# A change to a kernel

A Trainium2 kernel in raw Bass. Each change is traced through the code before it is run; then its result is given, and at the end why.

## The inputs

The reference program's inputs, by name, type and shape:

~~~text
x: float32 [2, 1024, 256]
ctx_768: float32 [2, 77, 192]
L0_attn_W_in: float32 [2064, 256]
L0_attn_b_in: float32 [2064]
L0_attn_in_ln_w: float32 [256]
L0_attn_in_ln_b: float32 [256]
L0_attn_W_out: float32 [256, 512]
L0_attn_out_ln_w: float32 [256]
L0_attn_out_ln_b: float32 [256]
L0_attn_smear_factor: float32 [16]
L0_attn_log_scale: float32 [16]
L0_xattn_Wq: float32 [256, 1024]
L0_xattn_Wk: float32 [192, 1024]
L0_xattn_Wv: float32 [192, 1024]
L0_xattn_Wout: float32 [1024, 256]
L0_xattn_bout: float32 [256]
L0_ffn_gate_w: bfloat16 [32, 256]
L0_ffn_bias: float32 [32]
L0_ffn_W1: bfloat16 [32, 256, 128]
L0_ffn_W3: bfloat16 [32, 256, 128]
L0_ffn_W2: bfloat16 [32, 128, 256]
L0_ffn_sw1: bfloat16 [128, 256]
L0_ffn_sw3: bfloat16 [128, 256]
L0_ffn_sw2: bfloat16 [256, 128]
L1_attn_Wq: float32 [256, 1024]
L1_attn_Wk: float32 [256, 256]
L1_attn_Wv: float32 [256, 256]
L1_attn_Wo: float32 [1024, 256]
L1_xattn_Wq: float32 [256, 256]
L1_xattn_bq: float32 [256]
L1_xattn_Wkv: float32 [512, 192]
L1_xattn_bkv: float32 [512]
L1_xattn_Wo: float32 [256, 256]
L1_xattn_bo: float32 [256]
L1_ffn_Ws1: float32 [256, 128]
L1_ffn_Ws2: float32 [128, 256]
L1_ffn_W1: float32 [8, 256, 128]
L1_ffn_W2: float32 [8, 128, 256]
L1_ffn_Wr: float32 [256, 8]
L2_attn_Wq: float32 [256, 256]
L2_attn_Wk: float32 [256, 256]
L2_attn_Wv: float32 [256, 256]
L2_attn_Wo: float32 [256, 256]
L2_xattn_Wq: float32 [256, 256]
L2_xattn_Wk: float32 [256, 192]
L2_xattn_Wv: float32 [256, 192]
L2_xattn_Wo: float32 [256, 256]
L2_xattn_bo: float32 [256]
L2_ffn_prototypes: float32 [32, 256]
L2_ffn_B: float32 [32, 16, 256]
L2_ffn_A: float32 [32, 256, 16]
L2_ffn_bias: float32 [32, 256]
L2_ffn_temp: float32 []
L3_attn_W_dq: float32 [128, 256]
L3_attn_W_uq: float32 [256, 128]
L3_attn_W_dkv: float32 [128, 256]
L3_attn_W_uk: float32 [256, 128]
L3_attn_W_uv: float32 [256, 128]
L3_attn_W_o: float32 [256, 256]
L3_xattn_g_x: float32 [256]
L3_xattn_b_x: float32 [256]
L3_xattn_g_c: float32 [192]
L3_xattn_b_c: float32 [192]
L3_xattn_Wq: float32 [256, 1024]
L3_xattn_Wk: float32 [192, 1024]
L3_xattn_Wv: float32 [192, 1024]
L3_xattn_Wo: float32 [1024, 256]
L3_ffn_ln_scale: float32 [256]
L3_ffn_ln_bias: float32 [256]
L3_ffn_attn_w: float32 [256, 256]
L3_ffn_attn_b: float32 [256]
L3_ffn_gate_w: float32 [8, 256]
L3_ffn_w1: float32 [8, 256, 1024]
L3_ffn_b1: float32 [8, 1024]
L3_ffn_w2: float32 [8, 1024, 256]
L3_ffn_b2: float32 [8, 256]
L3_ffn_next_w: float32 [256, 256]
L3_ffn_next_b: float32 [256]
~~~

## The kernel

This version passes the check below. Parts that the changes do not touch are left out, as marked.

~~~python
from contextlib import ExitStack, contextmanager
import concourse.bass as bass
from concourse import mybir
F32 = mybir.dt.float32
U32 = mybir.dt.uint32
BF16 = mybir.dt.bfloat16
ALU = mybir.AluOpType
ACT = mybir.ActivationFunctionType
AX = mybir.AxisListType
P = 128
D = 256
DC = D // P
# ... lines 13 to 45 left out
    def wait(self, at=None):
# ... lines 47 to 228 left out
def causal_units(dh):
    per = min(TB, 512 // dh)
# ... lines 231 to 241 left out
def cross_units(dh, keys, n_blocks):
# ... lines 243 to 255 left out
def attention(k, name, units, heads, dk, dh, qt, kt, v_all, o_all, kv_of=1, n_keys=N, key_rows=P):
# ... lines 257 to 260 left out
    U = len(units)
# ... lines 262 to 265 left out
    before = [sum(len(u.turns) for u in units[:i]) for i in range(U + 1)]
    G = before[-1]
    OG = units[-1].group + 1
    per = units[0].per
    with Phase(k, name) as ph:
# ... lines 271 to 273 left out
        vs = ph.sb("v", [key_rows, HB, nblk, dh]) if small else None
# ... lines 275 to 282 left out
        S = [k.ps[:, 0:2, :].rearrange("p b c -> p (b c)"), k.ps[:, 2:4, :].rearrange("p b c -> p (b c)")]
        TP = [k.ps[:, 4, :], k.ps[:, 5, :]]
        O = [k.ps[:, 6, :], k.ps[:, 7, :]]
        steps = [(p, u) for p in range(HB) for u in range(U)]
        W = HB * U
        def groups_before(n):
            return (n // U) * G + before[n % U]
        with nc.Block() as block:
            @block.sync
            def _(sp):
                with times(sp, turns) as t:
                    base = t * W
                    for p in range(HB):
                        sp.wait_ge(ph.s["values"], base + (p + 1) * U)
# ... lines 297 to 305 left out
            def _(pool):
                if not small:
                    return
                with times(pool, turns) as t:
                    for p in range(HB):
                        kh = t * HB + p if kv_of == 1 else (t * HB) // kv_of
                        pool.wait_ge(ph.s["values"], t * W + (p + 1) * U)
                        pool.sem_inc(ph.s["passed"], 1)
                        pool.tensor_copy(vs[:, p, :, :], v_all[0:key_rows, :, ds(kh * dh, dh)]).then_inc(v_ready[p], 1)
            @block.tensor
            def _(pe):
                pe.sem_inc(ph.s["values"], W)
                with times(pe, turns) as t:
                    base = t * W
                    def scores(n):
# ... lines 321 to 326 left out
                        s = S[n % 2]
# ... lines 328 to 346 left out
                    def values(n):
# ... lines 348 to 355 left out
                        for j, blocks in enumerate(u.values):
                            o = O[og % 2][:, (u.slot + j) * dh:(u.slot + j + 1) * dh]
# ... lines 358 to 370 left out
            def _(act):
                act.sem_inc(ph.s["exps"], 2)
                with times(act, turns) as t:
                    base = t * W
                    for n, (p, i) in enumerate(steps):
# ... lines 376 to 381 left out
                        for j, c0, c1 in u.exps:
                            ins = act.activation(probs[:, n % 2, c0:c1], S[n % 2][:, c0:c1], ACT.Exp,
# ... lines 384 to 386 left out
            def _(dve):
                dve.sem_inc(ph.s["moved"], 2)
                dve.sem_inc(ph.s["normed"], 2)
                with times(dve, turns) as t:
                    base = t * W
                    def maximum(n):
# ... lines 393 to 395 left out
                        if cross:
                            w = u.maxima[0][1]
                            src = S[n % 2][:, 0:GT * u.step].rearrange("p (j c) -> p j c", j=GT)[:, :, 0:w]
                            ins = dve.tensor_reduce(nmax[:, n % 2, 0:GT], src, AX.X, ALU.max, negate=True)
                        else:
                            ins = dve.tensor_reduce(nmax[:, n % 2, 0:1], S[n % 2][:, 0:u.maxima[0][1]], AX.X, ALU.max, negate=True)
# ... lines 402 to 412 left out
                    def norm(n):
# ... lines 414 to 423 left out
                        src = O[og % 2][:, 0:per * dh].rearrange("p (t d) -> p t d", d=dh)
                        h = t * HB + p
                        dst = o_all[:, tile0:tile0 + per, ds(h * dh, dh)]
                        dve.tensor_tensor(dst, src, rsum[:, og % 2, :, None].to_broadcast([P, per, dh]), ALU.mult).then_inc(ph.s["normed"], 1)
# ... lines 428 to 436 left out
class Stack:
    def __init__(self, dh, q_parts, k_parts, rows, max_rows, m0, m_row, m_chunk, q_fill=1.0):
        self.dh, self.q_parts, self.k_parts, self.rows, self.max_rows = dh, q_parts, k_parts, rows, max_rows
# ... lines 440 to 444 left out
QC = 512
# ... lines 446 to 457 left out
class Plan:
    def __init__(self, steps, key_rows, n_keys, lead, invert_at, spread_at):
# ... lines 460 to 462 left out
        self.first_unit = [sum(len(st.units) for st in steps[:s]) for s in range(len(steps) + 1)]
# ... lines 464 to 467 left out
    def lay(self, PR, C, ones):
        S = len(self.steps)
# ... lines 470 to 473 left out
        before = [add(it) for s in range(self.lead) for it in self.maxima(s)]
        for s, st in enumerate(self.steps):
            todo = self.maxima(s + self.lead) if s + self.lead < S else []
# ... lines 477 to 482 left out
            for n in range(self.first_unit[s], self.first_unit[s + 1]):
# ... lines 484 to 495 left out
        rest = [add(("spread", s, 0)) for s in range(S - self.spread_at, S)]
# ... lines 497 to 517 left out
class FirstSlot:
    def __init__(self, k, name, keep, plan, G, stack, q, kk, kv_of=1, q_pos=None, k_pos=None, side=None):
        self.plan, self.G, self.stack, self.q, self.kk, self.kv_of, self.q_pos, self.k_pos = plan, G, stack, q, kk, kv_of, q_pos, k_pos
# ... lines 521 to 523 left out
        self.ks = keep.enter_context(k.nc.sbuf_tensor(f"{name}_ks0", [P, self.KH, C, plan.n_keys], F16, **where))
# ... lines 525 to 529 left out
        pool.wait_ge(self.s["filled"], 1)
        pool.memset(self.qs[stack.m0:stack.m_row + 2, stack.m_chunk, :, :, :], stack.q_fill).then_inc(self.s["filled"], 1)
        pool.wait_ge(self.s["filled"], 2)
    def queries(self, sp):
        dh, G = self.stack.dh, self.G
        sp.wait_ge(self.s["filled"], 2)
        sp.sem_inc(self.s["loading"], 1)
        for c, r0, part in self.stack.q_parts:
            rows = self.q[part][0:G * dh].rearrange("(h d) n -> d h n", d=dh)
            for g in range(self.GB):
                sp.dma_start(self.qs[r0:r0 + dh, c, g, :, :], rows[:, :, g * QC:(g + 1) * QC]).then_inc(self.s["loaded"], 16)
    def keys(self, sp):
        dh = self.stack.dh
        sp.sem_inc(self.s["loading"], 1)
        for c, r0, part in self.stack.k_parts:
            rows = self.kk[part][0:self.KH * dh].rearrange("(h d) n -> d h n", d=dh)
            sp.dma_start(self.ks[r0:r0 + dh, :, c, :], rows[:, :, 0:self.plan.n_keys]).then_inc(self.s["loaded"], 16)
    def places(self, sp):
        sp.sem_inc(self.s["loading"], 1)
        for g in range(self.GB):
            rows = self.q_pos[0:self.G, :, g * QC:(g + 1) * QC]
            sp.dma_start(self.qs[99:102, 0, g, :, :], rows.rearrange("h r n -> r h n")).then_inc(self.s["loaded"], 16)
        sp.dma_start(self.ks[96:99, :, 0, :], self.k_pos[0:self.G, :, 0:T].rearrange("h r n -> r h n")).then_inc(self.s["loaded"], 16)
def packed_attention(k, name, plan, G, stack, q, kk, v_all, o_t, kv_of=1, q_pos=None, k_pos=None, gate=None, split=False, scratch=None, first=None):
    nc = k.nc
    dh = stack.dh
    MR = P // G
    own_sums = dh < MR
    C = len(stack.rows)
    R = stack.m_row
    GQ = QC // P
    KR = plan.key_rows
    KH = G if kv_of == 1 else 1
    steps, units = plan.steps, plan.units
    S, U = len(steps), len(units)
    PR = G // 2
    GB = T // QC
    LEAD, INV, SPR = plan.lead, plan.invert_at, plan.spread_at
    pairs = not own_sums and G == 2
    SR = P // 4
    SLOTS = 5 if split else 4 if pairs else 3
    LAG = 2 if split else 0
    FULL = 3
    def by_dve(n):
        return False
    def lows(n):
        return sum(not by_dve(m) for m in range(n + 1)), sum(by_dve(m) for m in range(n + 1))
    LOADS = LEAD // 2 + 2
    OWN = 1 if first else 0
    KEEP = SPR + 1
    RAW = SPR + 2
    TBS = S // 2
    YC = G * QC // P
    n_ld = len(stack.q_parts) * GB + len(stack.k_parts) + (GB + 1 if q_pos is not None else 0)
    items, before, beside, rest = plan.lay(PR, C, not own_sums)
    turned_at = {s: a + 1 for a, (what, s, i) in enumerate(items) if what == "turn"}
    spread_of = {s: a + 1 for a, (what, s, i) in enumerate(items) if what == "spread"}
    def parts_of(s):
# ... lines 588 to 595 stand in the diff
        adds.append(adds[-1] + PR + (units[n][1].off != units[n - 1][1].off))
    with Phase(k, name) as ph:
        qs = [first.qs if first and i == 0 else ph.sb(f"qs{i}", [P, C, GB, G, QC], F16) for i in range(LOADS)]
        ks = [first.ks if first and i == 0 else ph.sb(f"ks{i}", [P, KH, C, plan.n_keys], F16) for i in range(LOADS)]
        if first:
            ph.sems.extend(first.sems)
        in_scratch = FULL * G * QC
        probs = scratch[:, 0:in_scratch].rearrange("p (f g q) -> p f g q", g=G, q=QC) if split else ph.sb("probs", [P, SLOTS, G, QC])
        ph_hi, ph_lo = (ph.sb(n, [P, SLOTS, G, QC], F16) if split else None for n in ("p_hi", "p_lo"))
        v_hi, v_lo = (ph.sb(n, [P] + list(v_all.shape[1:]), F16) if split else None for n in ("v_hi", "v_lo"))
        nmax = ph.sb("nmax", [P, LEAD, 2, G, GQ])
        masked = wide_mask = None
        if in_reduce:
            masked, wide_mask = ph.sb("masked", [P, 3 if own_sums else 2, QC], BF16), ph.sb("wide_mask", [P, QC], BF16)
        mh, ml = ph.sb("mh", [G * GQ, LEAD, P], F16), ph.sb("ml", [G * GQ, LEAD, P], F16)
        o_raw = ph.sb("o_raw", [P, RAW, QC])
        both = ph.sb("both", [P, G, QC]) if paired else None
        sums = None if own_sums else scratch[:, in_scratch:in_scratch + 2 * QC].rearrange("p (i q) -> p i q", q=QC) if split else ph.sb("sums", [P, 2, QC])
        ones = None if own_sums else ph.sb("ones", [P, SR], F16 if split else F32)
        y_col, r_col = ph.sb("y_col", [P, 2, KEEP, YC]), ph.sb("r_col", [P, KEEP, YC])
        r_parts = ph.sb("r_parts", [P, 2, KEEP, YC], F16)
        r_row = ph.sb("r_row", [P, KEEP, QC], F16)
        spread = ph.sb("spread", [P, P], F16)
        ph.sems_of("cleared zeroed k_filled q_filled a_done maxed merged split b_done exps values evac recips inverted loading gated c_ld joined v_upper v_lower low_pool low_dve mask_ready added totaled")
        ld = [ph.sem(f"ld{i}") for i in range(LOADS)]
        m_ld = [ph.sem(f"m_ld{i}") for i in range(LEAD)]
        y_ld = [ph.sem(f"y_ld{i}") for i in range(KEEP)]
        r_ld = [ph.sem(f"r_ld{i}") for i in range(KEEP)]
        SA = [k.ps[:, i, :] for i in ((0, 1, 7) if own_sums else (0, 1))]
        NSA = len(SA)
        SB = [k.ps[0:KR, 2 + 2 * i:4 + 2 * i, :] for i in range(2)]
        X = [k.ps[:, 6, :], k.ps[:, 6, :]]
        Y = k.ps[:, 7, :]
        NX = 1
        s_ = ph.s
        EV = 1 if own_sums else 2
        n_clear = 1 if own_sums else 2
        with nc.Block() as block:
            @block.sync
            def _(sp):
                def load(tb):
                    st = steps[2 * tb]
                    slot = tb % LOADS
                    if tb >= LOADS:
                        sp.wait_ge(s_["b_done"], PR * plan.first_unit[2 * (tb - LOADS) + 2])
                    else:
                        sp.wait_ge(s_["k_filled"], slot + 1 - OWN)
                        sp.wait_ge(s_["q_filled"], slot + 1 - OWN)
                    h0, b = st.heads[0], st.batch
                    sp.sem_inc(s_["loading"], 1)
                    hk = h0 // kv_of
                    for c, r0, part in stack.q_parts:
                        rows = q[part][h0 * dh:(h0 + G) * dh].rearrange("(h d) n -> d h n", d=dh)
                        for g in range(GB):
                            sp.dma_start(qs[slot][r0:r0 + dh, c, g, :, :], rows[:, :, b * T + g * QC:b * T + (g + 1) * QC]).then_inc(ld[slot], 16)
                    for c, r0, part in stack.k_parts:
                        rows = kk[part][hk * dh:(hk + KH) * dh].rearrange("(h d) n -> d h n", d=dh)
                        sp.dma_start(ks[slot][r0:r0 + dh, :, c, :], rows[:, :, b * plan.n_keys:(b + 1) * plan.n_keys]).then_inc(ld[slot], 16)
                    if q_pos is not None:
                        for g in range(GB):
                            rows = q_pos[h0:h0 + G, :, b * T + g * QC:b * T + (g + 1) * QC]
                            sp.dma_start(qs[slot][99:102, 0, g, :, :], rows.rearrange("h r n -> r h n")).then_inc(ld[slot], 16)
                        sp.dma_start(ks[slot][96:99, :, 0, :], k_pos[h0:h0 + G, :, b * T:(b + 1) * T].rearrange("h r n -> r h n")).then_inc(ld[slot], 16)
                def maximum_rows(s):
                    st = steps[s]
                    sp.wait_ge(s_["maxed"], turned_at[s])
                    for i, m in enumerate((mh, ml)):
                        sp.dma_start(qs[(s // 2) % LOADS][R + i:R + i + 1, stack.m_chunk, st.q0 // QC, :, :], m[:, s % LEAD, :]).then_inc(m_ld[s % LEAD], 16)
                sp.dma_start(spread[:], k.a["c_spread"][0 if G == 4 else 1]).then_inc(s_["c_ld"], 16)
                for tb in range(OWN, min(LOADS, TBS)):
# ... lines 666 to 687 stand in the diff
            def _(pool):
                for i in range(OWN, LOADS):
                    pool.memset(ks[i][stack.m0:R + 2, :, stack.m_chunk, :], 1.0).then_inc(s_["k_filled"], 1)
                    pool.wait_ge(s_["k_filled"], i + 1 - OWN)
                    pool.memset(qs[i][stack.m0:R + 2, stack.m_chunk, :, :, :], stack.q_fill).then_inc(s_["q_filled"], 1)
                    pool.wait_ge(s_["q_filled"], i + 1 - OWN)
                pool.memset(r_row[:], 0.0).then_inc(s_["cleared"], 1)
                if not own_sums:
                    pool.wait_ge(s_["cleared"], 1)
                    pool.memset(ones[:], 1.0).then_inc(s_["cleared"], 1)
                pool.wait_ge(s_["cleared"], n_clear)
                if split:
                    pool.wait_ge(s_["v_upper"], 1)
                    pool.tensor_tensor(v_lo[:], v_all[:], v_hi[:], ALU.subtract).then_inc(s_["v_lower"], 1)
                    for n, (s, u) in enumerate(units):
                        w = QC - u.off
                        if not by_dve(n):
                            pool.wait_ge(s_["exps"], n + 1)
                            pool.tensor_tensor(ph_lo[:, n % SLOTS, :, 0:w], probs[:, n % FULL, :, 0:w], ph_hi[:, n % SLOTS, :, 0:w], ALU.subtract).then_inc(s_["low_pool"], 1)
                    return
                def gated(s):
                    st = steps[s]
                    pool.wait_ge(s_["evac"], EV * s + 1)
                    b0 = st.batch * T + st.q0
                    raw = o_raw[:, s % RAW, :]
                    pool.tensor_tensor(raw, raw, gate[:, st.turn, b0:b0 + QC], ALU.mult).then_inc(s_["gated"], 1)
                if paired:
                    for n in range(1, U, 2):
                        s, u = units[n]
                        d = u.off - units[n - 1][1].off
                        a_, b_ = probs[:, (n - 1) % SLOTS, :, :], probs[:, n % SLOTS, :, :]
                        w = QC - u.off
                        if n >= 2:
                            pool.wait_ge(s_["totaled"], n // 2)
                        pool.wait_ge(s_["exps"], PR * n)
                        if d:
                            pool.tensor_copy(both[:, :, 0:d], a_[:, :, 0:d]).then_inc(s_["added"], 1)
                        for pr in range(PR):
                            heads = slice(2 * pr, 2 * pr + 2)
                            pool.wait_ge(s_["exps"], PR * n + pr + 1)
                            pool.tensor_tensor(both[:, heads, d:d + w], a_[:, heads, d:d + w], b_[:, heads, 0:w], ALU.add).then_inc(s_["added"], 1)
                        if s and n == plan.first_unit[s] + 1:
# ... lines 730 to 736 stand in the diff
                        if own_sums:
                            pool.dma_start(y_col[:, 0, s % KEEP, :], o_raw[dh:P:MR, s % RAW, :]).then_inc(y_ld[s % KEEP], 16)
                        for half in range(0 if own_sums else parts_of(s)):
                            pool.dma_start(y_col[:, half, s % KEEP, :], sums[half * G * SR:(half + 1) * G * SR:SR, s % 2, :]).then_inc(y_ld[s % KEEP], 16)
                        if gate is not None:
                            b0 = st.batch * T + st.q0
                            raw = o_raw[:, s % RAW, :]
                            pool.tensor_tensor(raw, raw, gate[:, st.turn, b0:b0 + QC], ALU.mult).then_inc(s_["gated"], 1)
                    s = n - INV + 1
                    if s >= 0:
                        pool.wait_ge(s_["recips"], s + 1)
                        for x in range(2):
                            pool.dma_start(r_row[x * G:(x + 1) * G, s % KEEP, :], r_parts[:, x, s % KEEP, :]).then_inc(r_ld[s % KEEP], 16)
            @block.tensor
            def _(pe):
                def item(a):
                    what, s, i = items[a]
                    st = steps[s]
                    slot = (s // 2) % LOADS
                    sa = SA[a % NSA]
                    if what == "max":
                        if i == 0 and s % 2 == 0:
                            if first and s == 0:
                                pe.wait_ge(first.s["loaded"], 16 * n_ld)
                            else:
                                pe.wait_ge(ld[slot], 16 * n_ld * (s // 2 // LOADS + (0 if first and slot == 0 else 1)))
                        if a >= NSA:
                            pe.wait_ge(s_["maxed"], a - NSA + 1)
                        f = st.firsts[i]
                        for j in range(f.n):
                            col = j * f.step
                            q0 = (f.tile + j) * P
                            ins = pe.matmul(sa[:, col:col + f.w], qs[slot][0:stack.max_rows, 0, st.q0 // QC, f.p, q0:q0 + P],
                                            ks[slot][0:stack.max_rows, f.p if KH > 1 else 0, 0, f.key:f.key + f.w], start=True, stop=in_reduce or not f.masked)
                        if f.masked and not in_reduce:
                            ins = pe.matmul(sa[:, f.w - P:f.w], k.ident_b[:], k.mask[:], start=False, stop=True)
                    elif what == "turn":
                        pe.wait_ge(s_["maxed"], a)
                        if st.merge:
                            pe.wait_ge(s_["merged"], plan.merges[s + 1])
                        ins = pe.transpose(sa[0:G * GQ, 0:P], nmax[:, s % LEAD, 0, :, :].rearrange("p g t -> p (g t)"), k.ident[:])
                    else:
                        pe.wait_ge(s_["maxed"], a - NSA + 1)
                        pe.wait_ge(r_ld[s % KEEP], 32 * (s // KEEP + 1))
                        if s == 0:
                            pe.wait_ge(s_["cleared"], n_clear)
                            pe.wait_ge(s_["c_ld"], 16)
                        ins = pe.matmul(sa, spread[:], r_row[:, s % KEEP, :], start=True, stop=True)
                    ins.then_inc(s_["a_done"], 1)
                def scores(n, pr):
                    s, u = units[n]
                    st = steps[s]
                    slot = (s // 2) % LOADS
                    if u.first and pr == 0:
                        pe.wait_ge(m_ld[s % LEAD], 32 * (s // LEAD + 1))
                    w = QC - u.off
                    x = n * PR + pr
                    if x >= 2:
                        pe.wait_ge(s_["exps"], x - 1)
                    for half in range(2):
                        p = 2 * pr + half
                        for d, r in enumerate(stack.rows):
                            ins = pe.matmul(SB[x % 2][:, half, 0:w], ks[slot][0:r, p if KH > 1 else 0, d, u.key:u.key + KR],
# ... lines 800 to 803 left out
                def values(n):
                    s, u = units[n]
                    w = QC - u.off
                    if split:
# ... lines 808 to 816 left out
                        for t, (v, p_part) in enumerate(terms):
                            for p, h in enumerate(steps[s].heads):
                                ins = pe.matmul(X[0][p * MR:(p + 1) * MR, u.off:QC], v[:, u.vb, (h // kv_of) * MR:(h // kv_of + 1) * MR], p_part[:, n % SLOTS, p, 0:w],
# ... lines 820 to 822 left out
                    if u.first and s >= NX:
                        pe.wait_ge(s_["evac"], EV * (s - 1) + 1 if paired else EV * (s - NX + 1))
                    for p, h in enumerate(steps[s].heads):
                        v = v_all[:, u.vb, (h // kv_of) * MR:(h // kv_of + 1) * MR]
                        ins = pe.matmul(X[s % 2][p * MR:(p + 1) * MR, u.off:QC], v, probs[:, n % SLOTS, p, 0:w], start=u.first, stop=u.last)
                    if own_sums or paired:
                        ins.then_inc(s_["values"], 1)
                def pair_totals(n):
                    s, u = units[n - 1]
                    pe.wait_ge(s_["added"], adds[n // 2 + 1])
                    if n == 1:
                        pe.wait_ge(s_["cleared"], n_clear)
# ... lines 835 to 839 left out
                def totals(n):
                    s, u = units[n]
                    if n == 0:
                        pe.wait_ge(s_["cleared"], n_clear)
# ... lines 844 to 852 left out
                    n0 = plan.first_unit[s]
                    halves = parts_of(s)
                    if (n - n0) % halves < halves - 1:
                        return
                    for m in range(n - halves + 1, n + 1):
                        u, w = units[m][1], QC - units[m][1].off
                        half = (m - n0) % halves
                        for p in range(G):
                            r0 = (half * G + p) * SR
                            ins = pe.matmul(Y[r0:r0 + SR, u.off:QC], ones[:], probs[:, m % SLOTS, p, 0:w], start=m - n0 < halves, stop=u.last or m + halves >= plan.first_unit[s + 1])
                        ins.then_inc(s_["values"], 1)
                for a in before:
                    item(a)
                for pr in range(PR):
                    scores(0, pr)
                for n in range(U):
                    for pr in range(PR):
                        if n + 1 < U:
                            scores(n + 1, pr)
                        for a in beside[n][pr]:
                            item(a)
                    done = range(n, n + 1)
                    if split:
                        done = range(n - LAG - 1, n - LAG + 1) if n % 2 and n > LAG else ()
                    for m in done:
                        values(m)
                    for a in beside[n][PR]:
                        item(a)
                    for m in done if not own_sums and not paired else ():
                        totals(m)
                    if paired and n % 2 == 0 and n:
                        pair_totals(n - 1)
                    for a in beside[n][PR + 1]:
                        item(a)
                for n in range(U - LAG, U):
                    values(n)
                    totals(n)
                if paired:
                    pair_totals(U - 1)
                for a in rest:
                    item(a)
            @block.scalar
            def _(act):
                def evacuate(s):
                    act.wait_ge(s_["values"], plan.first_unit[s + 1])
                    if s >= RAW:
                        act.wait_ge(s_["maxed"], spread_of[s - RAW])
                    act.activation(o_raw[:, s % RAW, :], X[s % 2], ACT.Copy).then_inc(s_["evac"], 1)
                    if not paired:
                        evacuate_sums(s)
                def evacuate_sums(s):
                    if not own_sums:
                        if paired:
                            act.wait_ge(s_["totaled"], plan.first_unit[s + 1] // 2)
                        if s >= 2:
                            act.wait_ge(y_ld[(s - 2) % KEEP], y_full[s - 2])
                        act.activation(sums[:, s % 2, :], Y, ACT.Copy).then_inc(s_["evac"], 1)
                if KR < P:
                    act.wait_ge(s_["zeroed"], 1)
                if split:
                    act.activation(v_hi[:], v_all[:], ACT.Copy).then_inc(s_["v_upper"], 1)
# ... lines 914 to 920 stand in the diff
                        if n >= FULL:
                            lows_pool, lows_dve = lows(n - FULL)
                            if by_dve(n - FULL):
                                act.wait_ge(s_["low_dve"], lows_dve)
                            else:
                                act.wait_ge(s_["low_pool"], lows_pool)
                        act.wait_ge(s_["b_done"], n + 1)
                        act.activation(ph_hi[:, n % SLOTS, :, 0:w], SB[n % 2][:, :, 0:w], ACT.Exp)
                        act.activation(probs[:, n % FULL, :, 0:w], SB[n % 2][:, :, 0:w], ACT.Exp).then_inc(s_["exps"], 1)
                        continue
                    if n >= SLOTS:
                        act.wait_ge(s_["values"], n - SLOTS + 1)
                        if paired:
                            act.wait_ge(s_["added"], adds[(n - SLOTS) // 2 + 1])
                    for pr in range(PR):
                        x = n * PR + pr
                        act.wait_ge(s_["b_done"], x + 1)
                        act.activation(probs[0:KR, n % SLOTS, 2 * pr:2 * pr + 2, 0:w], SB[x % 2][:, :, 0:w], ACT.Exp).then_inc(s_["exps"], 1)
                    if u.first and s:
                        evacuate(s - 1)
                    if paired and s and n == plan.first_unit[s] + 1:
                        evacuate_sums(s - 1)
                evacuate(S - 1)
                if paired:
                    evacuate_sums(S - 1)
            @block.vector
            def _(dve):
                def item(a):
                    what, s, i = items[a]
                    st = steps[s]
                    sa = SA[a % NSA]
                    dve.wait_ge(s_["a_done"], a + 1)
                    if what == "max":
                        f = st.firsts[i]
                        src = sa[:, 0:f.w] if f.n == 1 else sa[:, 0:f.n * f.step].rearrange("p (t m) -> p t m", m=f.step)[:, :, 0:f.w]
                        high = nmax[:, s % LEAD, f.chunk, f.p, f.tile:f.tile + f.n]
                        if f.masked and in_reduce:
                            dve.tensor_tensor_reduce(out=masked[:, a % NSA, 0:f.w], in0=src, in1=wide_mask[:, QC - f.w:QC], scale=-1.0, scalar=3e38,
                                                     op0=ALU.add, op1=ALU.min, accum_out=high).then_inc(s_["maxed"], 1)
                        else:
                            dve.tensor_reduce(high, src, AX.X, ALU.max, negate=True).then_inc(s_["maxed"], 1)
                        if st.merge and i == len(st.firsts) - 1:
                            dve.wait_ge(s_["maxed"], a + 1)
                            both = [nmax[:, s % LEAD, c, :, :] for c in range(2)]
                            dve.tensor_tensor(both[0], both[0], both[1], ALU.min).then_inc(s_["merged"], 1)
                    elif what == "turn":
                        if s >= LEAD:
                            dve.wait_ge(m_ld[s % LEAD], 32 * (s // LEAD))
                        dve.tensor_copy(mh[:, s % LEAD, :], sa[0:G * GQ, 0:P]).then_inc(s_["split"], 1)
                        dve.wait_ge(s_["split"], s + 1)
                        dve.tensor_tensor(ml[:, s % LEAD, :], sa[0:G * GQ, 0:P], mh[:, s % LEAD, :], ALU.subtract).then_inc(s_["maxed"], 1)
                    else:
                        b0 = st.batch * T + st.q0
                        dve.wait_ge(s_["gated"] if gate is not None else s_["evac"], s + 1 if gate is not None else EV * s + 1)
                        dve.tensor_tensor(o_t[:, st.turn, b0:b0 + QC], sa, o_raw[:, s % RAW, :], ALU.mult).then_inc(s_["maxed"], 1)
                def invert(s):
                    dve.wait_ge(y_ld[s % KEEP], y_full[s])
                    y = y_col[:, 0, s % KEEP, :]
                    if parts_of(s) == 2:
                        dve.tensor_tensor(y, y, y_col[:, 1, s % KEEP, :], ALU.add).then_inc(s_["joined"], 1)
                        dve.wait_ge(s_["joined"], join[s + 1])
                    r, hi, lo = r_col[:, s % KEEP, :], r_parts[:, 0, s % KEEP, :], r_parts[:, 1, s % KEEP, :]
                    dve.reciprocal(r, y).then_inc(s_["inverted"], 1)
                    dve.wait_ge(s_["inverted"], 2 * s + 1)
                    dve.tensor_scalar(hi, r, RAISE, None, ALU.mult).then_inc(s_["inverted"], 1)
                    dve.wait_ge(s_["inverted"], 2 * s + 2)
                    dve.scalar_tensor_tensor(out=lo, in0=r, scalar=RAISE, in1=hi, op0=ALU.mult, op1=ALU.subtract).then_inc(s_["recips"], 1)
                if KR < P:
                    dve.memset(probs[HALF:P], 0.0).then_inc(s_["zeroed"], 1)
                if in_reduce:
                    dve.memset(wide_mask[:, 0:QC - P], 0.0).then_inc(s_["mask_ready"], 1)
                    dve.tensor_copy(wide_mask[:, QC - P:QC], k.mask[:]).then_inc(s_["mask_ready"], 1)
                    dve.wait_ge(s_["mask_ready"], 2)
                for a in before:
                    item(a)
                for n in range(U):
                    for part in beside[n]:
                        for a in part:
                            item(a)
                    if split and by_dve(n):
                        w = QC - units[n][1].off
                        dve.wait_ge(s_["exps"], n + 1)
# ... lines 1003 to 1010 stand in the diff
    nc = k.nc
    with Phase(k, name) as ph:
        tail_bias = ph.sb("bias", [P, D]) if bias is not None else None
        own = [ph.sb("ln_w", [P, D]), ph.sb("ln_b", [P, D])] if pre else None
        tail = Tail(ph, x_in, tail_bias, own)
        w = ph.sb("w", [P, FC, D])
        ph.sems_of("w_ld")
        n_ld = 16 * (1 + (bias is not None) + 2 * bool(pre))
        Y = [k.ps[:, b:b + 2, :].rearrange("p b (t d) -> p (b t) d", d=D) for b in (2, 6)]
        tail.y_of = lambda g: Y[g % 2]
        with nc.Block() as block:
            @block.sync
            def _(sp):
                sp.dma_start(w[:], weight_rows(wo)).then_inc(ph.s["w_ld"], 16)
                tail.load(sp, 0)
                if bias is not None:
                    sp.dma_start(tail_bias[:], bias).then_inc(ph.s["w_ld"], 16)
                if pre:
                    sp.dma_start(own[0][:], pre[0]).then_inc(ph.s["w_ld"], 16)
                    sp.dma_start(own[1][:], pre[1]).then_inc(ph.s["w_ld"], 16)
                for g in range(1, NG):
                    tail.load(sp, g)
            @block.tensor
            def _(pe):
                pe.wait_ge(ph.s["w_ld"], n_ld)
                for g in range(NG):
                    after(pe, ph.s["r_done"], max(g - 1, 0))
                    for t in range(GT):
                        tile = (g * GT + t) * P
                        for c in range(FC):
                            ins = pe.matmul(Y[g % 2][:, t, :], o_t[:, c, tile:tile + P], w[:, c, :], start=c == 0, stop=c == FC - 1)
                    ins.then_inc(ph.s["y_ready"], 1)
                    if g:
                        tail.tensor(pe, g - 1)
                tail.tensor(pe, NG - 1)
            @block.scalar
            def _(act):
                for g in range(NG):
                    tail.scalar(act, g)
            @block.vector
            def _(dve):
                dve.wait_ge(ph.s["w_ld"], n_ld)
                for g in range(NG):
                    tail.vector(dve, g)
def turn_out(k, name, o_t, dh, MR, x_in):
    nc = k.nc
    FC = o_t.shape[1]
    with Phase(k, name) as ph:
        tail = Tail(ph, x_in)
        y = k.ps[:, 0:4, :].rearrange("p t (h r) -> p t h r", r=MR)[:, :, :, 0:dh]
        tail.y_of = lambda g: y
        tail.tp = k.ps[:, 4:6, :]
        tail.by_head = dh
        with nc.Block() as block:
            @block.sync
            def _(sp):
                for g in range(NG):
                    tail.load(sp, g)
# ... lines 1069 to 1235 left out
def l0_self_attention(k, x_in, x_out):
    nc, a = k.nc, k.a
    H, E = 16, 512
    DH = E // H
# ... lines 1240 to 1243 left out
    with ExitStack() as keep:
        v_all = keep.enter_context(nc.sbuf_tensor("l0_v_all", [P, NT, E], F32))
        gate = k.res[:, 0:EC * N].rearrange("p (c n) -> p c n", n=N)
        plan = causal_plan(H, 4)
        early = FirstSlot(k, "l0a", keep, plan, 4, STACK_32, qt, kt, q_pos=q_pos, k_pos=k_pos)
# ... lines 1249 to 1425 left out
        with nc.sbuf_tensor("l0_o_t", [P, EC, N], F32) as o_t:
            packed_attention(k, "l0a", plan, 4, STACK_32, qt, kt, v_all, o_t, q_pos=q_pos, k_pos=k_pos, gate=gate, first=early)
# ... lines 1428 to 1623 left out
def l0_cross_to_l1_self_attention(k, x_in, x_out):
    nc, a = k.nc, k.a
    H, KV, DH = 16, 4, 64
# ... lines 1627 to 1629 left out
    with ExitStack() as keep:
        v_all = keep.enter_context(nc.sbuf_tensor("l1_v_all", [P, NT, FK], F32, side="right"))
        plan = causal_plan(H, 2, 3)
        early = FirstSlot(k, "l1a", keep, plan, 2, STACK_64, qt, kt, kv_of=H // KV, side="right")
# ... lines 1634 to 1660 left out
        with nc.sbuf_tensor("l1_o_t", [P, FQ // P, N], F32) as o_t:
            packed_attention(k, "l1a", plan, 2, STACK_64, qt, kt, v_all, o_t, kv_of=H // KV, split=True, first=early, scratch=k.xtr.rearrange("p c n -> p (c n)"))
# ... lines 1663 to 1678 left out
def l3_self_attention(k, x_in, x_out):
    nc, a = k.nc, k.a
    H, DH = 16, 16
    qt, kt = halves_of(k, "l3_q", D), halves_of(k, "l3_k", D)
    with ExitStack() as keep:
        MR = 2 * DH
        v_all = keep.enter_context(nc.sbuf_tensor("l3_v_all", [P, NT, H * MR], F32))
        o_t = keep.enter_context(nc.sbuf_tensor("l3_o_t", [P, H * MR // P, N], F32))
        by_head = v_all[:].rearrange("p t (h r) -> p t h r", r=MR)
        k_eff = keep.enter_context(nc.sbuf_tensor("l3_k_eff", [P, 1, D], F32))
        v_eff = keep.enter_context(nc.sbuf_tensor("l3_v_eff", [P, 1, D], F32))
        with Phase(k, "l3e") as ph:
# ... lines 1691 to 1695 left out
            with nc.Block() as block:
# ... lines 1697 to 1702 left out
                def _(pool):
                    pool.memset(by_head[:, :, :, DH:MR], 1.0).then_inc(ph.s["padded"], 1)
# ... lines 1705 to 1722 left out
        plan = causal_plan(H, 4)
        early = FirstSlot(k, "l3a", keep, plan, 4, STACK_16, qt, kt)
# ... lines 1725 to 1736 left out
        packed_attention(k, "l3a", plan, 4, STACK_16, qt, kt, v_all, o_t, first=early)
        turn_out(k, "l3o", o_t, DH, MR, None)
def context(k, name, kt, v_all, F, wk, wv, bk=None, bv=None, norm=None, pad=None):
# ... lines 1740 to 1744 left out
    with Phase(k, name) as ph:
# ... lines 1746 to 1763 left out
        split = isinstance(kt, dict)
        his, los = (ph.sb("his", [P, FC, NM], F16), ph.sb("los", [P, FC, NM], F16)) if split else (None, None)
        ph.sems_of("hi_done lo_done ld chain sd_ready turned cols prods k_moved v_moved k_st padded cleared v_cleared")
        bank = [k.ps[:, 0, :], k.ps[:, 1, :]]
        n_v = B * (F // W)
        with nc.Block() as block:
# ... lines 1770 to 1781 left out
            def _(pool):
                for t in (cb, wkb, wvb):
                    pool.memset(t[CR:P, :], 0.0).then_inc(ph.s["cleared"], 1)
                pool.wait_ge(ph.s["cleared"], 3)
                pool.memset(v_all[CR:P], 0.0).then_inc(ph.s["v_cleared"], 1)
            @block.tensor
            def _(pe):
                pe.wait_ge(ph.s["cleared"], 3)
# ... lines 1790 to 1869 left out
def cross_attention(k, name, H, DH, wq, wk, wv, wo, scale, bq=None, bk=None, bv=None, bo=None,
# ... lines 1871 to 1880 left out
    with ExitStack() as keep:
        G = 4 if DH <= 32 else 2
# ... lines 1883 to 1888 left out
        if stack:
            plan = context_plan(H, G)
            early = FirstSlot(k, f"{name}a", keep, plan, G, stack, qt, kt)
# ... lines 1892 to 1911 left out
        if stack:
            packed_attention(k, f"{name}a", plan, G, stack, qt, kt, v_all, o_t, first=early)
# ... lines 1914 to 1917 left out
def cross_operators(k, name, H, DH, shared, m_all, vp, wqt, wk, wv, wo, scale, norm=None, columns=None):
# ... lines 1919 to 1924 left out
    with Phase(k, name) as ph:
# ... lines 1926 to 1941 left out
        ph.sems_of("k_ld v_ld q_ld o_ld cleared chain sd_ready turned cols prods by_act by_dve vp_st")
# ... lines 1943 to 1949 left out
        with nc.Block() as block:
# ... lines 1951 to 1966 left out
            def _(pool):
                for t in (cb[CR:P, :], wks[CR:P, 1, :], wvs[CR:P, 1, :]):
                    pool.memset(t, 0.0).then_inc(ph.s["cleared"], 1)
            @block.tensor
            def _(pe):
                pe.wait_ge(ph.s["cleared"], 3)
# ... lines 1973 to 2096 left out
        k, s_, b = self.k, self.s, g % 2
# ... lines 2098 to 2112 left out
        k, s_, b, ch = self.k, self.s, g % 2, self.chain
# ... lines 2114 to 2152 left out
        self.before, self.before_b, self.ones = ph.sb("before", [P, P]), ph.sb("before_b", [P, P], BF16), ph.sb("ones", [P, P], BF16)
# ... lines 2154 to 2262 left out
def cross_rows(k, name, H, shared, m_all, vp, xq, bo=None, keep=None):
# ... lines 2264 to 2272 left out
    with Phase(k, name) as ph:
# ... lines 2274 to 2287 left out
        ph.sems_of("zeroed cleared scored maxed exps recips normed turned moved_d moved_a y_ready r_done counted chain ve_ready sd_ready rs_ready xn_ready xn_turned xts_ready "
                   "b_ld v_ld xin_ready")
        S = k.ps[:, 0:3, :].rearrange("p b c -> p (b c)")
# ... lines 2291 to 2293 left out
        s_ = ph.s
        with nc.Block() as block:
            @block.sync
            def _(sp):
# ... lines 2298 to 2302 left out
                if router:
# ... lines 2304 to 2306 left out
                    for c in range(rows.shape[0]):
                        sp.dma_start(rows[c], zeros[:]).then_inc(s_["cleared"], 16)
# ... lines 2309 to 2311 left out
            def _(pool):
# ... lines 2313 to 2317 left out
                for t in range(NT):
# ... lines 2319 to 2325 left out
                    if router and t == 2 * GT:
                        pool.wait_ge(s_["cleared"], 16 * (SLOTS0 // (2 * P)))
# ... lines 2328 to 2338 left out
            def _(pe):
                def scores(t):
# ... lines 2341 to 2343 left out
                    for d in range(DC):
                        for c, w in pieces:
                            ins = pe.matmul(S[:, c:c + w], xs[:, d, t * P:(t + 1) * P], m_all[:, d, i, c:c + w], start=d == 0, stop=d == DC - 1)
# ... lines 2347 to 2410 left out
            def _(act):
                def exps(t):
# ... lines 2413 to 2416 left out
                    for h in range(H):
                        ins = act.activation(probs[:, t % 2, h * KS:(h + 1) * KS], S[:, h * KS:(h + 1) * KS], ACT.Exp, bias=nmax[:, t % 2, h:h + 1],
# ... lines 2419 to 2447 left out
            def _(dve):
                ch = Count(dve, s_["chain"], 0, 0)
                def maxima(t):
                    dve.wait_ge(s_["scored"], t + 1)
                    dve.tensor_reduce(nmax[:, t % 2, :], S[:, 0:CW].rearrange("p (h m) -> p h m", m=KS), AX.X, ALU.max, negate=True).then_inc(s_["maxed"], 1)
# ... lines 2453 to 2467 left out
                def invert(t):
                    dve.wait_ge(s_["exps"], t + 1)
                    if t >= 2:
                        dve.wait_ge(s_["normed"], t - 1)
                    dve.reciprocal(rinv[:, t % 2, :], sums[:, t % 2, :]).then_inc(s_["recips"], 1)
# ... lines 2473 to 2494 left out
                invert(0)
                for n in range(1, NT + 1):
# ... lines 2497 to 2500 left out
                    if n < NT:
                        invert(n)
# ... lines 2503 to 2522 left out
def l0_cross_attention(k, route):
    a = k.a
    H, DH = 8, 128
# ... lines 2526 to 2622 left out
def experts(k, name, E, acc, gates, xt_all, w1, w2, w3=None, half=False):
    nc = k.nc
    I = P
# ... lines 2626 to 2628 left out
    with Phase(k, name) as ph:
# ... lines 2630 to 2635 left out
        ph.sems_of("x_hi x_lo h_done sl_ready hid_ready loading hid_hi hid_lo y_done added cleared")
# ... lines 2637 to 2642 left out
        LEAD = 2
# ... lines 2644 to 2647 left out
        with nc.Block() as block:
# ... lines 2649 to 2659 left out
            def _(pool):
                pool.memset(acc[:], 0.0).then_inc(ph.s["cleared"], 1)
# ... lines 2662 to 2669 left out
            def _(pe):
# ... lines 2671 to 2694 left out
                for i in range(LEAD):
                    hidden(0, i)
                for e, n in turns(pe):
                    for i in range(NG * n):
                        if n == 2 or i + LEAD < NG:
                            hidden(e, i + LEAD)
# ... lines 2701 to 2720 left out
            def _(dve):
# ... lines 2722 to 2728 left out
                dve.wait_ge(ph.s["cleared"], 1)
# ... lines 2730 to 2740 left out
                for i in range(LEAD):
                    hidden(0, i)
                for e, n in turns(dve):
# ... lines 2744 to 2752 left out
                    for i in range(NG * n):
                        if n == 2 or i + LEAD < NG:
                            hidden(e, i + LEAD)
                        add(i)
def routed_experts(k, name, route):
    nc = k.nc
    E, K, I = E0, K0, P
# ... lines 2760 to 2762 left out
    with Phase(k, name) as ph:
# ... lines 2764 to 2777 left out
        H = [k.ps[:, 2 + i, :].rearrange("p (m n) -> p m n", n=CAP0) for i in range(2)]
# ... lines 2779 to 2781 left out
        s_ = ph.s
# ... lines 2783 to 2990 left out
        s_ = ph.s
# ... lines 2992 to 3485 left out
~~~

## The check

Each version is built for the chip and then run in the instruction-level simulator with its race detector on. The run must end, and the outputs must be finite and agree with the reference within bounds. A version can fail by a data race, a semaphore race, a deadlock, NaN or inf, wrong values, a read of memory that it has not written, or a refusal by the build. The simulator fills memory that was never written with NaN and refuses most reads of bytes that still belong to an earlier tile. The race detector takes semaphore waits and drains, with what follows from them, as order. Queue order serves between TensorE's matmuls and transposes, except in the row-tile case below; on another engine it does not order a compute instruction's write after an earlier compute instruction's read, whatever the distance. It also counts as data races, when nothing orders them, two engines on one PSUM bank and 32-partition quadrant, reads included; two matmuls from different row tiles of one tiling mode into one bank and quadrant; and two Pool instructions in which different Q7 cores both read or both write the same 16 partitions, the cores being counted from each operand's start partition. A wait on an engine's compute instruction covers its earlier compute instructions. Most reads of SBUF or PSUM bytes last written under another tensor's name are refused, padding included.

## Change 1, to the kernel above

~~~diff
--- before.py
+++ after.py
@@ -588,8 +588,11 @@
         return 2 if split or pairs and len(steps[s].units) % 2 == 0 and all(u.off == 0 for u in steps[s].units[0:2]) else 1
     y_full = [16 * sum(parts_of(j) for j in range(s % KEEP, s + 1, KEEP)) for s in range(S)]
     join = [sum(parts_of(j) == 2 for j in range(s)) for s in range(S + 1)]
-    invert_after = [[s for s in range(S) if s + INV < S and plan.first_unit[s + INV + 1] - 1 == n] for n in range(U)]
+    turn_over = LAG + 1
+    at_unit = [plan.first_unit[s + 2] + 1 if split and s + 2 < S else plan.first_unit[s + INV + 1] - 1 if s + INV < S and not split else U for s in range(S)]
+    invert_after = [[s for s in range(S) if at_unit[s] == n] for n in range(U)]
     paired = not own_sums and G == 4
+    by_sp = split or paired or KR == P
     in_reduce = plan.key_rows == P
     adds = [0]
     for n in range(1, U, 2):
@@ -666,22 +669,26 @@
                     load(tb)
                 def sum_columns(s):
                     sp.wait_ge(s_["evac"], EV * (s + 1))
-                    for half in range(parts_of(s)):
+                    if own_sums:
+                        sp.dma_start(y_col[:, 0, s % KEEP, :], o_raw[dh:P:MR, s % RAW, :]).then_inc(y_ld[s % KEEP], 16)
+                    for half in range(0 if own_sums else parts_of(s)):
                         sp.dma_start(y_col[:, half, s % KEEP, :], sums[half * G * SR:(half + 1) * G * SR:SR, s % 2, :]).then_inc(y_ld[s % KEEP], 16)
                 def inverse_row(s):
                     sp.wait_ge(s_["recips"], s + 1)
+                    if s == 0:
+                        sp.wait_ge(s_["cleared"], n_clear)
                     for x in range(2):
                         sp.dma_start(r_row[x * G:(x + 1) * G, s % KEEP, :], r_parts[:, x, s % KEEP, :]).then_inc(r_ld[s % KEEP], 16)
                 for s in range(S):
-                    if (split or paired) and s > LEAD:
+                    if by_sp and s > LEAD:
                         sum_columns(s - LEAD - 1)
                     maximum_rows(s)
-                    if (split or paired) and s > LEAD:
+                    if by_sp and s > LEAD:
                         inverse_row(s - LEAD - 1)
                     tb = (s - LEAD - 1) // 2 + LOADS
                     if s >= LEAD and s % 2 and tb < TBS:
                         load(tb)
-                for s in range(S - LEAD - 1, S) if split or paired else ():
+                for s in range(S - LEAD - 1, S) if by_sp else ():
                     sum_columns(s)
                     inverse_row(s)
             @block.gpsimd
@@ -730,7 +737,7 @@
                             gated(s - 1)
                     gated(S - 1)
                     return
-                for n in range(S + INV - 1):
+                for n in range(0 if by_sp else S + INV - 1):
                     if n < S:
                         s, st = n, steps[n]
                         pool.wait_ge(s_["evac"], EV * (s + 1))
@@ -914,7 +921,7 @@
                 for n, (s, u) in enumerate(units):
                     w = QC - u.off
                     if split:
-                        if n - plan.first_unit[s] == LAG and s:
+                        if n - plan.first_unit[s] == turn_over and s:
                             evacuate(s - 1)
                         if n >= SLOTS:
                             act.wait_ge(s_["values"], n - SLOTS + 1)
@@ -1003,8 +1010,9 @@
                         dve.tensor_tensor(ph_lo[:, n % SLOTS, :, 0:w], probs[:, n % FULL, :, 0:w], ph_hi[:, n % SLOTS, :, 0:w], ALU.subtract).then_inc(s_["low_dve"], 1)
                     for s in invert_after[n]:
                         invert(s)
-                for s in range(max(S - INV, 0), S):
-                    invert(s)
+                for s in range(S):
+                    if at_unit[s] == U:
+                        invert(s)
                 for a in rest:
                     item(a)
 def project_columns(k, name, o_t, FC, wo, x_in, bias=None, pre=None):
~~~

### Trace

1. Hunks in order.
- Tables: `turn_over = LAG + 1`, the new `at_unit`, `invert_after` built from it, and `by_sp = split or paired or KR == P`.
- Sync: `sum_columns` gains the `own_sums` source `o_raw`. `inverse_row` gains a wait on `cleared` at s == 0. Three conditions become `by_sp`. Buffers y_col and r_row; semaphores y_ld, r_ld, recips and evac.
- Pool: the transfer loop becomes `range(0 if by_sp else ...)`.
- Scalar: the split evacuation moves from unit index 2 to index 3 of the next step (banks 6 and 7).
- Vector: the tail inverts the steps whose `at_unit` is U.

2. Which callers change? l0a (G=4, dh=32, MR=32) is paired and was already on sync. l1a is split and already on sync, but its evacuation and inversion times move. l3a (G=4, dh=16, MR=32) has own_sums true and paired false. `dve.memset(probs[HALF:P], 0.0)` under `KR < P` concerns plans with fewer key rows; a causal plan with 128 key rows gets `KR == P`, so l3a moves from Pool to sync. For unsplit plans `at_unit` is first_unit[s+INV+1]-1 when s+INV < S and U otherwise, which equals the old list plus the old tail.

3. Does l3a lose work when the Pool loop is emptied? The loop held the sum DMA, the gating and the inverse-row DMA. l3a passes no gate, so vector's spread item waits on `evac`, not `gated`. The two DMAs reappear on sync. The source `o_raw[16:128:32]` is 4 rows of 512 and the target is 128 by 16, 2048 fp32 each; `parts_of` is 1, so y_full rises by 16 per use, as one DMA gives. Neither DMA casts (F32 to F32, F16 to F16), so a hardware-generated DMA suits, by the Trainium skill's DMA page.

4. Is the new r_row write ordered after its memset? Pool formerly passed `pool.wait_ge(s_["cleared"], n_clear)` before its own DMA. Sync now waits `cleared >= n_clear` at s == 0: 1 for own_sums, 2 otherwise. Pool raises both before any split or paired loop, and increments 1 and 2 are separated by Pool's own wait. Later rows follow on the same sync queue after that wait. This closes for all three callers.

5. Are slots reused safely in l3a? y_col: sync runs sum_columns(s) after inverse_row(s-1), which waits recips >= s. That covers invert(s-KEEP), the last reader. o_raw: `act.wait_ge(s_["maxed"], spread_of[s - RAW])` stands before overwriting, and that spread needs r_ld, hence recips, hence y_ld, so the sum DMA has finished reading. y_ld: each increment of a slot is issued only after the earlier wait on it was met, by the same recips chain. r_ld and r_row rest on recips as they did on Pool.

6. Can sync block itself in l3a? At trip s it does sum(s-LEAD-1), maximum_rows(s), inverse(s-LEAD-1), then perhaps a load. The plan's defaults are in left-out lines. However, l0a calls the same `causal_plan(H, 4)` with H = 16 and already used this sync order. l3a's sums arrive earlier, with `evacuate(s - 1)` after the first unit of s against unit 1 in the paired form. Take LEAD = 2, INV = 2 as an illustration: at s = 5, inverse(2) needs vector to end step 4, while scores there need m_ld of step 5, already issued by maximum_rows(5). The load tb = 4 that follows is first needed by maxima of step 8 in step 6. No cycle appears.

7. Split: does evacuation at index 3 stall? Let f be the first unit of step s, even (steps of 4 and 8 units fit the causal shape). TensorE at n = f+1 issues values(f-2) and values(f-1) with totals, so `values` reaches f. That needs only scores(f+2), hence exps through unit f. Scalar at f+2 waits values >= f-2, issued at n = f-1. At f+3 evacuation waits f, which is available. TensorE first needs bank 6 for step s at n = f+3, where `done` is f, f+1; the preceding scores(f+4) need exps >= f+3, units through f+2, and those come before the evacuation on scalar. Then exp(f+3) needs scores issued at n = f+2. At f+5 scalar waits values >= f+1, issued at n = f+3. The later index closes with no cycle; a four-unit step still has index 3.

8. Split inversion: is invert(s) at unit first_unit[s+2]+1 reachable? Evacuation of s comes at first_unit[s+1]+3, earlier. sum_columns(s) follows inverse_row(s-1), which needs invert(s-1) at first_unit[s+1]+1, also earlier. evacuate_sums(s) waits y_ld of s-2, whose sum DMA follows invert(s-3) in step s-1. The last two steps have at_unit U; sync's tail alternates sum and inverse, matching vector's order. The order of s stays ascending, so `2 * s + 1` and `join[s + 1]` still count right.

9. Does vector meet spread(s) before invert(s)? TensorE's spread waits r_ld, so a spread item at or before unit 1 of step s+2 would deadlock. Its placement inside `beside` is left out. `rest` holds the last `spread_at` steps, so spread(s) belongs to about step s + spread_at. `causal_plan(H, 2, 3)` passes 3 for l1; with lead 3 the load at s = 3 would give tb = -1 + 3 = 2, a block already loaded, so 3 reads better as a later spread. Then spread(s) falls in step s+3, after invert(s). The printed lines show no conflict, though the constant itself is not seen.

10. Reuse in split: with KEEP = 4, spread(s-4) falls in step s-1, before invert(s) on vector, so the recips wait still protects r_row and r_ld. Loads follow inverse(s-LEAD-1); with LEAD = 2, that is invert in step s-1 for a load wanted in step s+1.

11. Forecast: a pass is expected. The riskiest new access is sync's r_row write in l3a, closed by `sp.wait_ge(s_["cleared"], n_clear)` and the recips wait. The remaining doubt is a deadlock if the split spread is placed early.

Verdict before the run: it passes the check (chance of passing: 85 in 100).

### Result

The version passed the check.

## Why change 1 passed

A near version failed with a data race:

~~~text
RaceCondition: Single-core race (core 0)
WRITE(l3a_r_row) without proper synchronization with prior op WRITE(l3a_r_row) which is Pool instruction #672, but this WRITE is only synchronized with Pool instructions through #671. The current op is SDMA packets on HWDGE queue of SP (qSPDynamicHW) engines 0,1,2,3 (#1121 on engine 0).
Prior Instruction I-24943 :  PL Memset wait:S[l3a_q_filled]>=2 out=[dt.float16@l3a_r_row_set:[[1536, 128], [1, 1536]]] mode=Const constant=0  update:S[l3a_cleared]++1
[cut]
~~~

From that version to this one:

~~~diff
--- before.py
+++ after.py
@@ -676,4 +676,6 @@
                 def inverse_row(s):
                     sp.wait_ge(s_["recips"], s + 1)
+                    if s == 0:
+                        sp.wait_ge(s_["cleared"], n_clear)
                     for x in range(2):
                         sp.dma_start(r_row[x * G:(x + 1) * G, s % KEEP, :], r_parts[:, x, s % KEEP, :]).then_inc(r_ld[s % KEEP], 16)
~~~

The weakest place is the move of l3a's inverse-row DMA from Pool to sync. l3a has `own_sums` true and is neither split nor paired, so `by_sp` is true for it only through `KR == P`, and `range(0 if by_sp else S + INV - 1)` empties Pool's loop. Pool had protected that DMA with its own `pool.wait_ge(s_["cleared"], n_clear)`, which stands before the loop. Sync inherits no such wait.

`recips` does not stand in for it. In the paired and split callers `pair_totals` and `totals` wait on `cleared` ahead of the sums that feed `invert`. l3a issues neither: its spread matmul waits on `cleared`, but only after the DMA.

The near version lacks only `if s == 0:` with `sp.wait_ge(s_["cleared"], n_clear)`. Its message names the pair: `PL Memset`, Pool instruction #672, on `l3a_r_row`, covered only through #671, against an SP-queue DMA writing `l3a_r_row`. The rule, from the check, is that semaphore waits order accesses and the two writes had none. With the added lines, `n_clear` is 1 in l3a, so the memset is complete before the first DMA, and later rows are issued by the same sync stream after that wait. Nothing here was run on a chip.

The trace in hindsight. Step 4 decided it, by finding the `cleared` wait that replaces Pool's.

Incomplete, though true of the callers that step 2 names: step 4, "This closes for all three callers". The printed code has four `packed_attention` calls; step 2 omits the one in `cross_attention`, whose `key_rows` is not printed.

The near message prints a 1536-element `r_row` row, so KEEP is 3 and SPR is 2 in l3a; with `q_filled` reaching 2, LOADS is 3, so LEAD is 2 or 3. INV stays unprinted.

Steps 6, 9 and 10 rested on left-out plan constants: LEAD = 2, INV = 2, the meaning of the 3 in l1a, and KEEP = 4. The pass settles step 9's doubt: no spread is placed early enough to deadlock in the simulator.

To carry over. When a DMA moves to another engine's queue, list the waits that stood before it on the old engine. For each variant of the kernel, check that the new queue repeats them or reaches them through a semaphore chain, as with the `cleared` wait for l3a.
